# Attention and selective-scan mixer layer with a ternary-weight feed-forward block

A Trainium2 kernel in raw Bass, and a series of changes to it. Each change is traced through the code, then its result is given.

The kernel runs four sequences through 32 slots of mixed attention and state-space work, then runs 16 feed-forward tiles. `schedule()` gives every item a tick, and `order(engine)` sorts all items by tick plus a per-engine lag, so that each engine walks its own list in a fixed order. In a slot, Pool fills a third of `hb` with `dbu`, DVE scans it, DVE or Pool multiplies it by `c_bc`, PE sums four such pieces into PSUM bank `Y_B`, and DVE's `yacc` empties the bank. Attention score units pass through a ring of three PSUM banks. Only counting semaphores order one engine against another, so every wait must name a count that the engine lists can reach.

## The inputs

The reference program's inputs, by name, type and shape:

~~~text
x: float32 [4, 512, 512]
ctx_1024: float32 [4, 512, 256]
L0_attn_w_qkv: float32 [512, 1536]
L0_attn_w_o: float32 [512, 512]
L0_xattn_in_proj_w: float32 [512, 256]
L0_xattn_conv_w: float32 [512, 4]
L0_xattn_conv_b: float32 [512]
L0_xattn_x_proj_w: float32 [48, 512]
L0_xattn_dt_proj_w: float32 [512, 16]
L0_xattn_dt_proj_b: float32 [512]
L0_xattn_A_log: float32 [512, 16]
L0_xattn_D: float32 [512]
L0_ffn_w_fc: float32 [2048, 512]
L0_ffn_w_proj: float32 [512, 2048]
~~~

## The kernel

This version passes the check below. Parts that the changes do not touch are left out, as marked.

~~~python
from contextlib import ExitStack
import concourse.bass as bass
from concourse import mybir
F32 = mybir.dt.float32
F32R = mybir.dt.float32r
BF16 = mybir.dt.bfloat16
ALU = mybir.AluOpType
ACT = mybir.ActivationFunctionType
AX = mybir.AxisListType
P = 128
B, L, DM = 4, 512, 512
NH, HD = 16, 32
HALF = HD // 2
DC, DS, DR, TAPS = 256, 16, 16, 4
FF = 4 * DM
LT = L // P
ET = DM // P
KD = DM // P
KC = DC // P
FT = FF // P
SCALE = float(HD) ** -0.5
EPS = 1e-5
EPS_Q = 1e-6
Q_B = 128.0
MASKED = -1e30
SLOTS = B * 8
SUBS = 4
CH = 256
XF = 7
P_AT = [0, 512, 1024, 896]
P_W = 1280
TICKS = 12
POOL_CH = (1, 3)
def schedule():
    out = []
    def at(slot, tick, *items):
        out.extend((TICKS * slot + tick, item) for item in items)
    def mixer(s):
        if s < SLOTS:
            for k in range(SUBS):
                j = SUBS * s + k
                at(s, 3 * k - 3, ("exp", j), ("dbu", j))
                at(s, 3 * k, ("scan", j))
                at(s, 3 * k + 1, ("ch", j))
                at(s, 3 * k + 3.2, ("y", j))
            at(s, 13, ("yacc", s))
            if s:
                at(s, -12, ("stack", s))
            for n in range(5):
                at(s, n, ("s", s, n))
                at(s, 6.5 + n, ("t", s, n))
            at(s, 5.5, ("mt", s))
            at(s, 12.5, ("pv", s))
            if s % 2:
                n = s // 2
                at(s, 13.2, ("zt", n))
                at(s, 15.5, ("zb", n))
                at(s, 16.6, ("norm", n))
    def before(b):
        s = 8 * (b - 1)
        if b == 0:
            for t in range(LT):
                at(-8, 2 * t, ("xload", b, t), ("ln1a", b, t))
                at(-8, 2 * t + 2, ("ln1b", b, t))
            at(-8, 0, ("cload", b))
            for et in range(ET):
                at(-7, 3 * et, ("inproj", b, et))
                at(-6, et, ("silu", b, et))
            at(-6, 6, ("xproj", b))
            at(-6, 8, *[("bcload", b, 0, k) for k in range(SUBS)])
# ... lines 71 to 73 left out
            gap = 3
        else:
            if b == 1:
                loads = [(0, 4), (0, 4.1), (2, 4.2), (2, 5.2)]
                sums = [(1, 8), (1, 9), (2, 4.5), (2, 5.5)]
                turns = [(2, 4), (2, 5), (2, 6), (2, 7)]
            else:
                loads = [(-1, 4), (-1, 4.1), (0, 10.6), (1, 1.6)]
                sums = [(0, 8 + 3 * t) for t in range(LT)]
# ... lines 83 to 98 left out
        for n, (slot, tick) in enumerate(times["rot"]):
            slot += s if b else 0
            second = tick + (gap if b == 0 else (6, 6, 8, 3)[n])
            at(slot, tick, ("rot", b, n, 0))
            at(slot, second, ("rot", b, n, 1))
            at(slot, second + 1.5, ("hi", b, n))
            at(slot, second + 2.2, ("lo", b, n))
        for et, (slot, tick) in enumerate(times["dt"]):
            slot += s if b else 0
            at(slot, tick, ("dt", b, et))
            at(slot, tick + 1.8, ("delta", b, et))
        for n, (slot, tick) in enumerate(times["v"]):
            at(slot + (s if b else 0), tick, ("v", b, n // 2, n % 2))
        for k in range(SUBS):
            at(8 * b + 3, 3 * k + 3, ("bcload", b, 1, k))
    def after(b):
        s = 8 * (b + 1)
        at(s, 0, ("resid", b))
        for n, (slot, tick) in enumerate(((0, 8), (1, 2), (1, 8), (2, 2))):
            at(s + slot, tick, ("wo", b, n // 2, n % 2))
        at(s + 2, 4, ("ln2a", b))
        at(s + 2, 6, ("ln2b", b))
        for et in range(ET):
            at(s + 4, 9.1 + 0.5 * et, ("gate", b, et))
            at(s + 5 + et // 2, (5.5, 10)[et % 2], ("yt", b, et))
        at(s + 7, 0, ("x2store", b))
    def weights():
        for w, start in ((0, TICKS * (SLOTS - 7)), (1, TICKS * SLOTS)):
            at(0, start, ("fwload", w))
            step = (5, 1.5)[w]
            for c in range(4):
                at(0, start + (12, 7)[w] + step * c, ("wsum", w, c))
            begin = start + (12, 7)[w] + 4 * step
            at(0, begin, ("wtot", w))
            for c in range(4):
                at(0, begin + 2 + (6, 2.5)[w] * c, ("tern", w, c))
    def feed_forward(t):
        s = SLOTS + 1 + t
        at(max(s - 3, SLOTS), 0, ("fxload", t))
        if t == 0:
            at(SLOTS, 1.2, ("xa", t), ("xb", t), ("xc", t))
        else:
            at(s - 2, 3.6, ("xa", t))
            at(s - 2, 5.6, ("xb", t))
            at(s - 2, 7.6, ("xc", t))
        at(s - 1, 8.5, ("xt", t))
        for n in range(4):
            at(s, 2 * n, ("fc", t, n))
            at(s + 1, 2 * n + 1, ("ht", t, n))
        at(s, 8.6, ("hstat", t))
        at(s, 9.4, ("hnmr", t))
        for h in range(2):
            at(s, 9.6 + 0.7 * h, ("hn", t, h))
            at(s, 12 + 0.4 * h, ("hq", t, h))
        at(s, 11.7, ("hscale", t))
        at(s + 1, 9, ("proj", t))
    for s in range(SLOTS):
        mixer(s)
    for b in range(B):
        before(b)
        after(b)
    weights()
    for t in range(B * LT):
        feed_forward(t)
    return out
LAG = {
    "pe": {"ln1b": 0.6, "zt": 0.6},
    "act": {"ln1b": 1.2, "inproj": 0.6, "xproj": 0.6, "dt": 0.6, "v": 0.8, "mt": 0.3, "t": 0.5, "zb": 0.6,
            "xt": 0.6, "fc": 1.2, "ht": 0.9},
    "dve": {"s": 0.5, "inproj": 1.2, "rot": 0.8, "wo": 0.9, "gate": 0.5, "yt": 0.6, "zt": 1.2,
            "wtot": 0.6, "xt": 1.2, "fc": 2.0, "ht": 1.5, "hn": 0.8, "proj": 3.2},
    "pool": {"ln1a": 0.1, "ln2a": 0.4, "xa": 0.1, "xb": 0.1, "hstat": 0.1},
    "sp": {"xproj": 1.0, "lo": 0.5, "proj": 4.0},
}
def order(engine):
    lag = LAG[engine]
    return [item for _, item in sorted(((t + lag.get(i[0], 0), i) for t, i in schedule()), key=lambda x: x[0])]
ORDER = {engine: order(engine) for engine in LAG}
def chunk_uses():
    holds, number, last = [], {}, {}
    for item in ORDER["pe"]:
        kind, *a = item
        if kind not in ("rot", "v", "wo"):
            continue
        key = (kind, a[0], a[1])
        if key not in number:
            number[key] = len(holds)
            holds.append(a[1] + {"rot": 0, "v": 4, "wo": 6}[kind])
        last[number[key]] = item
    return holds, number, last
CHUNK, CHUNK_OF, LAST_USER = chunk_uses()
LOAD_AFTER = {item: c + 2 for c, item in LAST_USER.items() if c + 2 < len(CHUNK)}
EMPTIED_BY = {"ln1b": "act", "inproj": "act", "xproj": "act", "dt": "act", "v": "act", "zb": "act",
              "rot": "dve", "wo": "dve", "yt": "dve", "zt": "dve", "wtot": "dve"}
TASK = {item: n for n, item in enumerate(x for x in ORDER["pe"] if x[0] in EMPTIED_BY)}
FREED = {}
# ... lines 195 to 197 left out
TURNS = [x for x in ORDER["pe"] if x[0] in ("xt", "ht")]
assert all([x for x in ORDER[e] if x[0] in ("xt", "ht")] == TURNS for e in ("act", "dve"))
TURN = {item: n for n, item in enumerate(TURNS)}
SCRATCH = {x[:3]: n for n, x in enumerate(x for x in ORDER["dve"] if x[0] in ("lo", "delta"))}
SCRATCH.update({("rot" if k[0] == "lo" else "dt", *k[1:]): n for k, n in list(SCRATCH.items())})
def scratch_after(item):
    return SCRATCH[item] + 1
def layer_kernel(nc, t_in, out):
    sems = {}
    with ExitStack() as ctx:
        base = [(nc.sbuf_base + 31) // 32 * 32]
        def sb(name, shape, dt=F32):
            size = 4 if dt in (F32, F32R) else 2
            n = size
            for d in shape[1:]:
                n *= d
            at = base[0]
            base[0] += (n + 31) // 32 * 32
            assert base[0] <= nc.sbuf_usable_end, (name, base[0], nc.sbuf_usable_end)
            return nc.alloc_sbuf_tensor_at(name, shape, dt, offset=at)
        def sem(name):
            sems[name] = ctx.enter_context(nc.semaphore(name))
            return sems[name]
# ... lines 221 to 306 left out
        ps = ctx.enter_context(nc.psum_tensor("ps", [P, 8, 512], F32))
        M = [ps[:, 0, :], ps[:, 1, :]]
        R = [ps[:, 2 + n, :] for n in range(3)]
        O_B, Z_B = ps[:, 5, :], ps[:, 6, :]
        Y_B = ps[:, 7, :]
        UP = [ps[:, 2, :], ps[:, 3, :]]
        TR = [ps[:, 4, :], ps[:, 7, :]]
        DOWN = [ps[:, 5, :], ps[:, 6, :]]
        qk_d = nc.dram_tensor("qk_d", [B, 2, NH, 4, HALF, L], F32, kind="Internal").ap()
        bc_d = nc.dram_tensor("bc_d", [B, 2 * DS, L], F32, kind="Internal").ap()
        x2_d = nc.dram_tensor("x2_d", [B, LT, P, DM], F32, kind="Internal").ap()
# ... lines 318 to 324 left out
        hl_stored = sem("hl_stored")
        bc_stored = sem("bc_stored")
        x2_stored = sem("x2_stored")
        pool_set = sem("pool_set")
        a_exp = sem("a_exp")
        a_ready = sem("a_ready")
        pick_ready = sem("pick_ready")
        m_full = sem("m_full")
        m_free = {"act": sem("m_free_act"), "dve": sem("m_free_dve")}
        ln1_var = sem("ln1_var")
        ln1_rstd = sem("ln1_rstd")
        ln1_done = sem("ln1_done")
        conv_done = sem("conv_done")
        u_ready = sem("u_ready")
        sp_ready = sem("sp_ready")
        delta_ready = sem("delta_ready")
        du_ready = sem("du_ready")
        scratch_free = sem("scratch_free")
        rot_done = sem("rot_done")
        hi_ready = sem("hi_ready")
        da_ready = sem("da_ready")
        dbu_ready = sem("dbu_ready")
        scan_done = sem("scan_done")
        ch_done = {"dve": sem("ch_done_dve"), "pool": sem("ch_done_pool")}
        y_done = sem("y_done")
        yacc_done = sem("yacc_done")
        s_full = sem("s_full")
        max_done = sem("max_done")
        m_row_ready = sem("m_row_ready")
        t_full = sem("t_full")
        p_ready = sem("p_ready")
        pv_done = sem("pv_done")
        z_copied = sem("z_copied")
        norm_done = sem("norm_done")
        ln2_var = sem("ln2_var")
        ln2_rstd = sem("ln2_rstd")
        ln2_ready = sem("ln2_ready")
        gate_ready = sem("gate_ready")
        gated = sem("gated")
        act_own = sem("act_own")
        dve_own = sem("dve_own")
        fw_in = [sem("fw_in0"), sem("fw_in1")]
        wsum_ready = sem("wsum_ready")
        tern_done = sem("tern_done")
        xf_in = [sem(f"xf_in{i}") for i in range(XF)]
        fx_var = sem("fx_var")
        fx_pow = sem("fx_pow")
        xq_done = sem("xq_done")
        tr_full = sem("tr_full")
# ... lines 374 to 385 left out
        CONSTS = [
            (ident, t_in["ident"]), (pick_f, t_in["pick"]), (in_w, t_in["in_w"]), (small, t_in["small"]),
            (xp_w, t_in["xp_w"]), (dt_w, t_in["dt_w"]), (cos, t_in["cos"]), (sin, t_in["sin"]),
        ]
        ALL_CONSTS = 16 * len(CONSTS)
        def sub(j):
            return j // 32, j // 16 % 2, j // 4 % 4, j % 4
        def freed(eng, n):
            if n >= 2:
                who, count = FREED[n - 2]
                eng.wait_ge(m_free[who], count)
        def emptied(eng, n):
            who, count = FREED[n]
            eng.wait_ge(m_free[who], count)
        def wait_ch(eng, j):
            mine = "pool" if j % SUBS in POOL_CH else "dve"
            eng.wait_ge(ch_done[mine], sum((i % SUBS in POOL_CH) == (mine == "pool") for i in range(j + 1)))
        def ring_free(r):
            if r >= 3:
                p, n = divmod(r - 3, 11)
                if n < 5:
                    nc.tensor.wait_ge(max_done, 5 * p + n + 1)
                elif n == 5:
                    nc.tensor.wait_ge(m_row_ready, p + 1)
                else:
                    nc.tensor.wait_ge(p_ready, 5 * p + n - 5)
        def slots_over(eng):
            eng.wait_ge(t_full, 5 * SLOTS)
            eng.wait_ge(pv_done, SLOTS)
            eng.wait_ge(y_done, SUBS * SLOTS)
            eng.wait_ge(yacc_done, SLOTS)
        class Own:
            def __init__(self, eng, s):
                self.eng, self.s, self.n = eng, s, 0
            def done(self, ins):
                ins.then_inc(self.s, 1)
                self.n += 1
            def settle(self):
                self.eng.wait_ge(self.s, self.n)
        S_UNITS = [[(0, 3, 0)], [(0, 2, 0), (0, 0, 384)], [(1, 3, 0)], [(1, 2, 0), (1, 0, 384)],
                   [(0, 1, 0), (1, 1, 256)]]
        T_UNITS = [[(0, 0, 0)], [(0, 1, 0), (0, 3, 384)], [(1, 0, 0)], [(1, 1, 0), (1, 3, 384)],
# ... lines 428 to 430 left out
        def _(sp):
            for dst, src in CONSTS:
                sp.dma_start(dst[:], src).then_inc(consts_in, 16)
            def load_chunk(c):
                sp.dma_start(w_ring[:, c % 2], t_in["w_attn"][CHUNK[c]]).then_inc(w_in[c % 2], 16)
            load_chunk(0)
            load_chunk(1)
            for item in ORDER["sp"]:
# ... lines 439 to 474 left out
                elif kind == "stack":
# ... lines 476 to 480 left out
                    for h in range(2):
# ... lines 482 to 484 left out
                        for dst, rows, src in ((q_st, (0, 64), q), (q_st, (64, 128), q), (k_st, (0, 64), k),
                                               (k_st, (64, 96), k[32:64]), (k_st, (96, 128), k[0:32])):
                            sp.dma_start(dst[rows[0]:rows[1], p % 2, h, :].bitcast(F32), src).then_inc(stack_in[p % 2], 16)
                elif kind == "resid":
                    b, = a
# ... lines 490 to 496 left out
                elif kind == "fwload":
# ... lines 498 to 503 left out
                    else:
                        sp.wait_ge(dbu_ready, SUBS * SLOTS)
                        for k in range(2):
                            wait_ch(sp, SUBS * SLOTS - 1 - k)
                    for c in range(4):
                        sp.dma_start(raw[w][:, c, :], t_in[("w_fc", "w_pr")[w]][:, FF * c:FF * c + FF]).then_inc(fw_in[w], 16)
                elif kind == "fxload":
                    t, = a
# ... lines 512 to 514 left out
                    else:
                        sp.wait_ge(t_full, 5 * SLOTS)
                    sp.dma_start(xf[:, t % XF, :], x2_d[t // LT, t % LT]).then_inc(xf_in[t % XF], 16)
                elif kind == "proj":
# ... lines 519 to 524 left out
        def _(pool):
# ... lines 526 to 535 left out
            for kind, *a in ORDER["pool"]:
                if kind == "dbu":
# ... lines 538 to 541 left out
                    if j >= 3:
                        pool.wait_ge(y_done, j - 2)
                    nc.gpsimd.tensor_tensor(hb[:, j % 3], du[:, et, :].unsqueeze(1).to_broadcast([P, 2, L]),
                                            b_bc[:, 2 * k:2 * k + 2, :], ALU.mult).then_inc(dbu_ready, 1)
# ... lines 546 to 573 left out
        def _(act):
# ... lines 575 to 579 left out
            for kind, *a in ORDER["act"]:
# ... lines 581 to 661 left out
                elif kind == "t":
# ... lines 663 to 670 left out
                    else:
                        dst = p_t[:, :, P_AT[2]:P_AT[2] + 256]
                        src = bank.rearrange("p (h n) -> p h n", h=2)
                    nc.scalar.activation(dst, src, ACT.Exp, scale=SCALE).then_inc(p_ready, 1)
                elif kind == "zt":
                    g, = a
# ... lines 677 to 724 left out
        def _(pe):
            pe.wait_ge(consts_in, ALL_CONSTS)
            pe.wait_ge(pool_set, 10)
            def chunk_in(c):
                pe.wait_ge(w_in[c % 2], 16 * (c // 2 + 1))
            for kind, *a in ORDER["pe"]:
# ... lines 731 to 788 left out
                elif kind == "s":
# ... lines 790 to 793 left out
                    for h, i, col in S_UNITS[n]:
                        w = P * (i + 1)
                        nc.tensor.matmul(bank[:, col:col + w], q_st[:, p % 2, h, P * i:P * i + P],
                                         k_st[:, p % 2, h, 0:w], start=True, stop=False)
                        mm = nc.tensor.matmul(bank[:, col + w - P:col + w], ident_b[:], mask_qk[:],
                                              start=False, stop=True)
                    mm.then_inc(s_full, 1)
                elif kind == "mt":
# ... lines 802 to 804 left out
                    for i in range(LT):
                        mm = nc.tensor.transpose(R[(11 * p + 5) % 3][0:2, P * i:P * i + P], m_col[:, i, :], ident[:])
                    mm.then_inc(s_full, 1)
                elif kind == "t":
# ... lines 809 to 813 left out
                    for h, jt, col in T_UNITS[n]:
                        w = L - P * jt
                        nc.tensor.matmul(bank[:, col:col + w], k_st[:, p % 2, h, P * jt:P * jt + P],
                                         q_st[:, p % 2, h, P * jt:L], start=True, stop=False)
                        nc.tensor.matmul(bank[:, col:col + P], ident_b[:], mask_kq[:], start=False, stop=False)
                        mm = nc.tensor.matmul(bank[:, col:col + w], pick[:, h, :], m_row[:, P * jt:L],
                                              start=False, stop=True)
                    mm.then_inc(t_full, 1)
                elif kind == "pv":
                    p, = a
                    b, sb_ = divmod(p, 8)
                    pe.wait_ge(p_ready, 5 * (p + 1))
                    emptied(pe, TASK["v", b, sb_ // 4, 1])
                    if p % 2 == 0 and p:
                        pe.wait_ge(norm_done, p // 2)
                    for jt in range(LT):
                        for h in range(2):
                            head = 2 * sb_ + h
                            rhs = p_t[:, h, P_AT[jt]:P_AT[jt] + L - P * jt]
                            for lhs, bank, quad in ((v_sb[:, jt, HD * head:HD * head + HD], O_B, 2 * (p % 2) + h),
                                                    (ones[:, 0:HD], Z_B, (2 * (p % 2) + h + 2) % 4)):
                                mm = nc.tensor.matmul(bank[HD * quad:HD * quad + HD, P * jt:L], lhs, rhs,
                                                      start=(jt == 0), stop=(jt == LT - 1))
                    mm.then_inc(pv_done, 1)
                elif kind == "y":
                    j, = a
                    wait_ch(pe, j)
                    if j % 4 == 0 and j:
                        pe.wait_ge(yacc_done, j // 4)
                    for m in range(2):
                        mm = nc.tensor.matmul(Y_B, ident[:], hb[:, j % 3, m, :], start=(j % 4 == 0 and m == 0),
                                              stop=(j % 4 == 3 and m == 1))
                    mm.then_inc(y_done, 1)
                elif kind == "wo":
                    b, c, tt = a
                    wc, n = CHUNK_OF[kind, b, c], TASK[(kind, *a)]
                    chunk_in(wc)
                    pe.wait_ge(norm_done, 4 * b + 4)
                    freed(pe, n)
                    for m in range(2):
                        t = 2 * tt + m
                        for g in range(KD):
                            mm = nc.tensor.matmul(M[n % 2][:, CH * m:CH * m + CH], o_t[:, g, P * t:P * t + P],
                                                  w_ring[:, wc % 2, g, :], start=(g == 0), stop=(g == KD - 1))
                    mm.then_inc(m_full, 1)
                elif kind == "zt":
                    g, = a
                    n = TASK[kind, g]
                    pe.wait_ge(z_copied, g + 1)
                    freed(pe, n)
                    for i in range(LT):
                        mm = nc.tensor.transpose(M[n % 2][:, P * i:P * i + P], z_sb[:, P * i:P * i + P], ident[:])
                    mm.then_inc(m_full, 1)
                elif kind == "zb":
                    g, = a
                    n = TASK[kind, g]
                    emptied(pe, TASK["zt", g])
                    freed(pe, n)
                    for i in range(LT):
                        for q in range(4):
                            mm = nc.tensor.matmul(M[n % 2][HD * q:HD * q + HD, P * i:P * i + P],
                                                  z_rec[:, i, q:q + 1].to_broadcast([P, HD]), ident[:],
                                                  start=True, stop=True)
                    mm.then_inc(m_full, 1)
                elif kind == "yt":
# ... lines 879 to 882 left out
                    for lt in range(LT):
                        mm = nc.tensor.transpose(M[n % 2][:, P * lt:P * lt + P],
                                                 y_acc[:, b % 2, et, P * lt:P * lt + P], ident[:])
                    mm.then_inc(m_full, 1)
                elif kind == "wtot":
# ... lines 888 to 890 left out
                    freed(pe, n)
                    nc.tensor.matmul(M[n % 2][:, 0:4], ones[:], w_sum[:, w, :], start=True, stop=True)\
                        .then_inc(m_full, 1)
                elif kind in ("xt", "ht"):
# ... lines 895 to 904 left out
                    else:
                        pe.wait_ge(p_ready, 5 * SLOTS)
                        pe.wait_ge(yacc_done, SLOTS)
                    for d in range(4):
                        mm = nc.tensor.transpose(TR[tr % 2][:, P * d:P * d + P], src[:, P * d:P * d + P], ident[:])
                    mm.then_inc(tr_full, 1)
                elif kind == "fc":
# ... lines 912 to 916 left out
                    for d in range(KD):
                        for m, part in enumerate((xq_hi, xq_lo)):
                            mm = nc.tensor.matmul(UP[n % 2], part[:, t % 2, d, :], t_fc[:, d, 512 * n:512 * n + 512],
                                                  start=(d == 0 and m == 0), stop=(d == KD - 1 and m == 1))
                    mm.then_inc(fc_full, 1)
                elif kind == "proj":
                    t, = a
                    if t >= 2:
                        pe.wait_ge(y_ready, t - 1)
                    else:
                        pe.wait_ge(norm_done, SLOTS // 2)
                    pe.wait_ge(tern_done, 16)
                    pe.wait_ge(tr_free, TURN["ht", t, 3] + 1)
                    for k in range(FT):
                        for m, part in enumerate((hq_hi, hq_lo)):
                            mm = nc.tensor.matmul(DOWN[t % 2], part[:, k, :], t_pr[:, k, :],
                                                  start=(k == 0 and m == 0), stop=(k == FT - 1 and m == 1))
                    mm.then_inc(proj_full, 1)
        @block.vector
        def _(dve):
# ... lines 937 to 940 left out
            dve.wait_ge(a_exp, 1)
            v.tensor_scalar(a_neg[:], a_neg[:], -1.0, None, ALU.mult).then_inc(a_ready, 1)
            def scales(f, w):
                own.done(v.reciprocal(f[:, 9:10], f[:, 8:9]))
                own.done(v.tensor_scalar(f[:, 12:13], f[:, 8:9], gam_q[:, w:w + 1], None, ALU.mult))
                own.settle()
                own.done(v.tensor_scalar(f[:, 10:11], f[:, 9:10], Q_B, None, ALU.mult))
                own.settle()
            for kind, *a in ORDER["dve"]:
                if kind == "scan":
                    j, = a
                    dve.wait_ge(da_ready, j + 1)
                    dve.wait_ge(dbu_ready, j + 1)
                    h = hb[:, j % 3].rearrange("p a n -> p (a n)")
                    v.tensor_tensor_scan(h, da[:, j % 2].rearrange("p a n -> p (a n)"), h, 0.0, ALU.mult, ALU.add)\
                        .then_inc(scan_done, 1)
                elif kind == "ch":
                    j, = a
                    k = j % 4
                    if k in POOL_CH:
                        continue
                    dve.wait_ge(scan_done, j + 1)
                    v.tensor_tensor(hb[:, j % 3], hb[:, j % 3], c_bc[:, 2 * k:2 * k + 2, :], ALU.mult)\
                        .then_inc(ch_done["dve"], 1)
                elif kind == "yacc":
                    n, = a
                    b, half, et = n // 8, n // 4 % 2, n % 4
                    dve.wait_ge(y_done, 4 * n + 4)
                    y = y_acc[:, b % 2, et, :]
                    if half == 0:
                        if b >= 2:
                            dve.wait_ge(m_full, TASK["yt", b - 2, et] + 1)
                        ins = v.scalar_tensor_tensor(out=y, in0=u[:, et, :], scalar=d_skip[:, et, :], in1=Y_B,
                                                     op0=ALU.mult, op1=ALU.add)
                    else:
                        dve.wait_ge(yacc_done, n - 3)
                        ins = v.tensor_tensor(y, y, Y_B, ALU.add)
                    ins.then_inc(yacc_done, 1)
                elif kind == "ln1a":
                    b, t = a
                    i = LT * b + t
                    dve.wait_ge(x_in_s[i % 2], 16 * (i // 2 + 1))
                    own.settle()
                    own.done(v.bn_stats(stats[:, i % 2], x_in[:, i % 2, :]))
                    own.settle()
                    own.done(v.bn_aggr(mv[:, i % 2], stats[:, i % 2]))
                    own.settle()
                    v.tensor_scalar(mv[:, i % 2, 1:2], mv[:, i % 2, 1:2], EPS, None, ALU.add).then_inc(ln1_var, 1)
                elif kind == "ln1b":
                    b, t = a
# ... lines 991 to 994 left out
                elif kind == "inproj":
# ... lines 996 to 998 left out
                    for tap in range(TAPS - 1):
                        if tap:
                            dve.wait_ge(conv_done, 3 * i + tap)
                        v.scalar_tensor_tensor(out=u[:, et, :], in0=x_pad[:, tap:tap + L],
                                               scalar=conv_w[:, et, tap:tap + 1], in1=u[:, et, :],
                                               op0=ALU.mult, op1=ALU.add).then_inc(conv_done, 1)
                elif kind == "delta":
                    b, et = a
# ... lines 1007 to 1034 left out
                elif kind == "rot":
# ... lines 1036 to 1044 left out
                    dve.wait_ge(m_free["dve"], FREED[task][1])
                    v.tensor_tensor(tmp[:, 1, :], tmp[:, 1, :], tmp[:, 2, :], ALU.add).then_inc(rot_done, 1)
                elif kind == "lo":
                    b, n = a
# ... lines 1049 to 1052 left out
                elif kind == "s":
# ... lines 1054 to 1056 left out
                    if n == 4:
                        v.tensor_reduce(m_col[:, 1, :], bank.rearrange("p (h n) -> p h n", h=2), AX.X, ALU.max,
                                        negate=True).then_inc(max_done, 1)
                    else:
                        for h, i, col in S_UNITS[n]:
# ... lines 1062 to 1079 left out
                elif kind == "wo":
# ... lines 1081 to 1084 left out
                    dst = xr[:, 2 * tt:2 * tt + 2, CH * c:CH * c + CH]
                    v.tensor_tensor(dst, M[n % 2].rearrange("p (t n) -> p t n", t=2), dst, ALU.add)\
                        .then_inc(m_free["dve"], 1)
                elif kind == "ln2a":
# ... lines 1089 to 1094 left out
                        own.done(v.bn_aggr(mv2[:, t], stats2[:, t]))
                    own.settle()
                    v.tensor_scalar(ve2[:], mv2[:, :, 1], EPS, None, ALU.add).then_inc(ln2_var, 1)
                elif kind == "ln2b":
                    b, = a
                    dve.wait_ge(ln2_rstd, b + 1)
                    v.scalar_tensor_tensor(out=nmr2[:], in0=mv2[:, :, 0], scalar=-1.0, in1=rstd2[:],
                                           op0=ALU.mult, op1=ALU.mult).then_inc(ln2_ready, 1)
                elif kind == "gate":
                    b, et = a
                    dve.wait_ge(gate_ready, ET * b + et + 1)
                    dve.wait_ge(yacc_done, 8 * b + 4 + et + 1)
                    y = y_acc[:, b % 2, et, :]
                    v.tensor_tensor(y, y, gate[:], ALU.mult).then_inc(gated, 1)
                elif kind == "yt":
                    b, et = a
                    n = TASK[kind, b, et]
                    dve.wait_ge(m_full, n + 1)
                    dst = xr[:, :, P * et:P * et + P]
                    v.tensor_tensor(dst, M[n % 2].rearrange("p (t n) -> p t n", t=LT), dst, ALU.add)\
                        .then_inc(m_free["dve"], 1)
                elif kind == "wsum":
                    w, c = a
                    dve.wait_ge(fw_in[w], 64)
                    v.tensor_reduce(w_sum[:, w, c:c + 1], raw[w][:, c, :], AX.X, ALU.add, apply_absolute_value=True)\
                        .then_inc(wsum_ready, 1)
                elif kind == "wtot":
                    w, = a
                    n = TASK[kind, w]
                    g = gam[:, w:w + 1]
                    dve.wait_ge(m_full, n + 1)
                    v.tensor_reduce(g, M[n % 2][:, 0:4], AX.X, ALU.add).then_inc(m_free["dve"], 1)
                    emptied(dve, n)
                    own.done(v.tensor_scalar(g, g, 1.0 / (DM * FF), None, ALU.mult))
                    own.settle()
                    own.done(v.tensor_scalar(thr[:, w:w + 1], g, EPS_Q, 0.5, ALU.add, ALU.mult))
                    own.done(v.tensor_scalar(nthr[:, w:w + 1], g, EPS_Q, -0.5, ALU.add, ALU.mult))
                    own.done(v.tensor_scalar(gam_q[:, w:w + 1], g, 1.0 / Q_B, None, ALU.mult))
                    own.settle()
                elif kind == "tern":
                    w, c = a
                    n = 4 * w + c
                    dst = (t_fc[:, c, :], t_pr[:, 4 * c:4 * c + 4, :].rearrange("p a n -> p (a n)"))[w]
                    if n:
                        dve.wait_ge(tern_done, 2 * n)
                    v.tensor_scalar(low[:], raw[w][:, c, :], nthr[:, w:w + 1], None, ALU.is_lt).then_inc(tern_done, 1)
                    dve.wait_ge(tern_done, 2 * n + 1)
                    v.scalar_tensor_tensor(out=dst, in0=raw[w][:, c, :], scalar=thr[:, w:w + 1], in1=low[:],
                                           op0=ALU.is_gt, op1=ALU.subtract).then_inc(tern_done, 1)
                elif kind == "xa":
                    t, = a
                    f = fx[:, t % 4]
# ... lines 1147 to 1151 left out
                    own.settle()
                    v.tensor_scalar(f[:, 4:5], f[:, 1:2], EPS, None, ALU.add).then_inc(fx_var, 1)
                elif kind == "xb":
                    t, = a
                    f = fx[:, t % 4]
                    dve.wait_ge(fx_pow, 2 * t + 1)
                    own.done(v.tensor_scalar(f[:, 6:7], f[:, 1:2], f[:, 2:3], f[:, 2:3], ALU.mult, ALU.mult))
                    own.settle()
                    v.tensor_scalar(f[:, 5:6], f[:, 6:7], EPS_Q, None, ALU.add).then_inc(fx_var, 1)
                elif kind == "xc":
                    t, = a
                    f, x = fx[:, t % 4], xq[:, t % 2, :]
# ... lines 1164 to 1176 left out
                elif kind in ("xt", "ht"):
# ... lines 1178 to 1189 left out
                    v.scalar_tensor_tensor(out=dst, in0=TR[tr % 2].rearrange("p (k n) -> p k n", n=P), scalar=-Q_B,
                                           in1=hi.bitcast(F32), op0=ALU.max, op1=ALU.subtract).then_inc(tr_free, 1)
                elif kind == "fc":
                    t, n = a
                    dve.wait_ge(gelu_done, 4 * t + n + 1)
                    own.done(v.bn_stats(st_h[:, t % 2, n], h_sb[:, t % 2, 512 * n:512 * n + 512]))
                elif kind == "hstat":
# ... lines 1197 to 1200 left out
                    own.settle()
                    v.tensor_scalar(f[:, 4:5], f[:, 1:2], EPS_Q, None, ALU.add).then_inc(fh_var, 1)
                elif kind == "hnmr":
                    t, = a
# ... lines 1205 to 1223 left out
                elif kind == "proj":
# ... lines 1225 to 1228 left out
                    v.scalar_tensor_tensor(out=y_out[:, t % 2, :], in0=DOWN[t % 2], scalar=fh[:, t % 4, 12:13],
                                           in1=xf[:, t % XF, :], op0=ALU.mult, op1=ALU.add).then_inc(y_ready, 1)
def constants():
    import numpy as np
    pos = np.arange(L, dtype=np.float32)
    inv = (1.0 / np.float32(10000.0) ** (np.arange(0, HD, 2, dtype=np.float32) / np.float32(HD))).astype(np.float32)
    angle = np.tile((inv[:, None] * pos[None, :]).astype(np.float32), (P // HALF, 1))
    pick = np.zeros((2, 2, P), np.float32)
    pick[0, 0] = pick[1, 1] = 1.0
    return {
        "cos": np.cos(angle).astype(np.float32), "sin": np.sin(angle).astype(np.float32),
        "ident": np.eye(P, dtype=np.float32), "pick": pick,
    }
def kernel(**inputs):
# ... lines 1243 to 1246 left out
    def rows(w):
        return w.reshape(w.shape[0] // P, P, w.shape[1]).transpose(1, 0, 2)
# ... lines 1249 to 1258 left out
    def cols(m):
        return m.reshape(ET, P, -1).transpose(1, 0, 2)
# ... lines 1261 to 1276 left out
    t_in = {k[3:]: nc.dram_tensor(k, v.shape, mybir.dt.from_np(v.dtype), kind="ExternalInput").ap()
            for k, v in arrays.items()}
    out = nc.dram_tensor("out_y", (B, LT, P, DM), F32, kind="ExternalOutput").ap()
# ... lines 1280 to 1283 left out
~~~

## The check

Each version is built for the chip and then run in the instruction-level simulator with its race detector on. The run must end, and the outputs must be finite and agree with the reference within bounds. A version can fail by a data race (a PSUM bank conflict among them), a semaphore race, a deadlock, NaN or inf, wrong values, a read of memory that it has not written, or a refusal by the build. The simulator fills memory that was never written with NaN and refuses most reads of bytes that still belong to an earlier tile.

## Change 1, to the kernel above

~~~diff
--- before.py
+++ after.py
@@ -134,13 +134,10 @@
                 at(0, begin + 2 + (6, 2.5)[w] * c, ("tern", w, c))
     def feed_forward(t):
         s = SLOTS + 1 + t
-        at(max(s - 3, SLOTS), 0, ("fxload", t))
-        if t == 0:
-            at(SLOTS, 1.2, ("xa", t), ("xb", t), ("xc", t))
-        else:
-            at(s - 2, 3.6, ("xa", t))
-            at(s - 2, 5.6, ("xb", t))
-            at(s - 2, 7.6, ("xc", t))
+        at(s - 3, 0, ("fxload", t))
+        at(s - 2, 3.6, ("xa", t))
+        at(s - 2, 5.6, ("xb", t))
+        at(s - 2, 7.6, ("xc", t))
         at(s - 1, 8.5, ("xt", t))
         for n in range(4):
             at(s, 2 * n, ("fc", t, n))
~~~

The change gives tile 0 the same `xa`, `xb` and `xc` ticks as other tiles and drops the `max` that kept `fxload` from coming before `SLOTS`. Two things are to be checked: whether SP's `fxload` wait on `t_full` holds back no load that the remaining slots need, and whether every DVE item that `("xa", 0)` depends on precedes it in `ORDER["dve"]`.

`("fxload", 0)` now stands at 12·30 = 360 and SP waits there with `sp.wait_ge(t_full, 5 * SLOTS)`, that is 160. The last `stack` is also at 12·31 − 12 = 360, but `mixer` emits it first and `sorted` is stable, so it precedes. The last `bcload` is at 336. The slots lose no load.

`("xa", 0)` now stands at 12·31 + 3.6 = 375.6 in `ORDER["dve"]`. It takes the statistics of the tile that `fxload` brings, whose arrival `xf_in[0]` marks. DVE's `s` units of slot 31, with lag 0.5, stand at 372.5 to 376.5, so `("s", 31, 4)` is behind `xa`. The last `yacc`, at 385, is behind it too.

The circle closes in slot 31. DVE holds at `xa` for the load with `max_done` at 159. SP holds the load until `t_full` is 160; it is 155. PE's five `t` units stand behind `mt`, which transposes `m_col[:, i, :]`. `m_col[:, 1, :]` is written by `("s", 31, 4)`, behind `xa`.

Verdict: it deadlocks.

Result: the version deadlocked.

~~~text
DeadlockException: Deadlock detected!
simulate(): machine quiescent with 8 timeline(s) still parked — deadlock:
  Core 0: PE waits for DVE, DVE waits for SP, SP waits for PE.
  Core 0: PE is stuck at I-8370 (EventSemaphore, just before kernel.py:803): max_done (Sem142) is 159 and must be >= 160. DVE I-12251 (TensorReduce, kernel.py:1055) would add 1, but comes 4 instructions after I-12244, where DVE is stuck.
  Core 0: DVE is stuck at I-12244 (EventSemaphore, just before kernel.py:1146): xf_in0 (Sem160) is 0 and must be >= 16. SP I-844 (DMACopy, kernel.py:514) would add 16, but SP is stuck at it; 2 more instructions would add to it.
[cut]
~~~

## Change 2, to the kernel above

~~~diff
--- before.py
+++ after.py
@@ -42,8 +42,9 @@
                 at(s, 3 * k - 3, ("exp", j), ("dbu", j))
                 at(s, 3 * k, ("scan", j))
                 at(s, 3 * k + 1, ("ch", j))
-                at(s, 3 * k + 3.2, ("y", j))
-            at(s, 13, ("yacc", s))
+                at(s, 3 * k + 2.6, ("pair", j))
+                at(s, 3 * k + 4.2, ("y", j))
+            at(s, 14, ("yacc", s))
             if s:
                 at(s, -12, ("stack", s))
             for n in range(5):
@@ -346,6 +347,7 @@
         dbu_ready = sem("dbu_ready")
         scan_done = sem("scan_done")
         ch_done = {"dve": sem("ch_done_dve"), "pool": sem("ch_done_pool")}
+        pair_done = sem("pair_done")
         y_done = sem("y_done")
         yacc_done = sem("yacc_done")
         s_full = sem("s_full")
@@ -962,6 +964,11 @@
                     dve.wait_ge(scan_done, j + 1)
                     v.tensor_tensor(hb[:, j % 3], hb[:, j % 3], c_bc[:, 2 * k:2 * k + 2, :], ALU.mult)\
                         .then_inc(ch_done["dve"], 1)
+                elif kind == "pair":
+                    j, = a
+                    wait_ch(dve, j)
+                    v.tensor_tensor(hb[:, j % 3, 0, :], hb[:, j % 3, 0, :], hb[:, j % 3, 1, :], ALU.add)\
+                        .then_inc(pair_done, 1)
                 elif kind == "yacc":
                     n, = a
                     b, half, et = n // 8, n // 4 % 2, n % 4
~~~

The change schedules and implements a DVE `pair` step that adds half 1 of `hb` into half 0, and moves `y` and `yacc` one tick later. Two things are to be checked: whether the `y` matmuls add each half of `hb` into `Y_B` exactly once and ordered after `pair`, and whether the last `yacc` precedes `("xa", 0)` in `ORDER["dve"]`.

The `y` branch is unchanged: after `wait_ch(pe, j)` it issues matmuls for `m` 0 and 1 over `hb[:, j % 3, m, :]`. The new `pair` also begins with `wait_ch(dve, j)` and writes half 0 plus half 1 into half 0. For `j = 0` both are released by the same event, `ch_done["dve"]` reaching 1. `pair` then increments `pair_done`, but PE's `y` does not wait for it.

Ticks 2.6 and 4.2 fix positions inside each engine's own list only. The Trainium skill, "Trainium Architecture — The Big Picture", says that engines run in parallel and synchronize only through semaphores. PE's read of half 0 therefore races DVE's write to it, already in slot 0. Where the write lands first, half 1 enters `Y_B` twice, so a chip is harmed too.

The last `yacc` moves to 12·31 + 14 = 386 while `("xa", 0)` stays at 385.2, so that order is inverted as well. That inversion lies at the end of slot 31, far behind the first race.

Verdict: it fails with a data race.

Result: the version failed with a data race.

~~~text
RaceCondition: Single-core race (core 0)
READ(hb_108) without proper synchronization with prior op WRITE(hb_108) which is DVE instruction #64, but this READ is only synchronized with DVE instructions through #62.
Prior Instruction I-10415 : DVE TensorTensor wait:S[ch_done_dve]>=1 out=[dt.float32@hb_108_set:[[3072, 128], [1, 512]]] in=[dt.float32@hb_108_set:[[3072, 128], [1, 512]], dt.float32@hb_108_set+512:[[3072, 128], [1, 512]]] op=AluOpType.add  update:S[pair_done]++1
Current Instruction I-4100 :  PE Matmult wait:S[ch_done_dve]>=1 out=[dt.float32@ps_set+3584:[[4096, 128], [1, 512]]] in=[dt.float32@hb_108_set:[[3072, 128], [1, 512]], dt.float32@ident_49_set:[[128, 128], [1, 128]]] start_tensor_calc=True stop_tensor_calc=False tile_size=(128, 128) tile_position=(0, 0) 
~~~

## Change 3, to the kernel above

~~~diff
--- before.py
+++ after.py
@@ -42,8 +42,9 @@
                 at(s, 3 * k - 3, ("exp", j), ("dbu", j))
                 at(s, 3 * k, ("scan", j))
                 at(s, 3 * k + 1, ("ch", j))
-                at(s, 3 * k + 3.2, ("y", j))
-            at(s, 13, ("yacc", s))
+                at(s, 3 * k + 2.6, ("pair", j))
+                at(s, 3 * k + 4.2, ("y", j))
+            at(s, 14, ("yacc", s))
             if s:
                 at(s, -12, ("stack", s))
             for n in range(5):
@@ -136,7 +137,7 @@
         s = SLOTS + 1 + t
         at(max(s - 3, SLOTS), 0, ("fxload", t))
         if t == 0:
-            at(SLOTS, 1.2, ("xa", t), ("xb", t), ("xc", t))
+            at(SLOTS, 2.3, ("xa", t), ("xb", t), ("xc", t))
         else:
             at(s - 2, 3.6, ("xa", t))
             at(s - 2, 5.6, ("xb", t))
@@ -346,6 +347,7 @@
         dbu_ready = sem("dbu_ready")
         scan_done = sem("scan_done")
         ch_done = {"dve": sem("ch_done_dve"), "pool": sem("ch_done_pool")}
+        pair_done = sem("pair_done")
         y_done = sem("y_done")
         yacc_done = sem("yacc_done")
         s_full = sem("s_full")
@@ -837,13 +839,11 @@
                     mm.then_inc(pv_done, 1)
                 elif kind == "y":
                     j, = a
-                    wait_ch(pe, j)
+                    pe.wait_ge(pair_done, j + 1)
                     if j % 4 == 0 and j:
                         pe.wait_ge(yacc_done, j // 4)
-                    for m in range(2):
-                        mm = nc.tensor.matmul(Y_B, ident[:], hb[:, j % 3, m, :], start=(j % 4 == 0 and m == 0),
-                                              stop=(j % 4 == 3 and m == 1))
-                    mm.then_inc(y_done, 1)
+                    nc.tensor.matmul(Y_B, ident[:], hb[:, j % 3, 0, :], start=(j % 4 == 0), stop=(j % 4 == 3))\
+                        .then_inc(y_done, 1)
                 elif kind == "wo":
                     b, c, tt = a
                     wc, n = CHUNK_OF[kind, b, c], TASK[(kind, *a)]
@@ -962,6 +962,11 @@
                     dve.wait_ge(scan_done, j + 1)
                     v.tensor_tensor(hb[:, j % 3], hb[:, j % 3], c_bc[:, 2 * k:2 * k + 2, :], ALU.mult)\
                         .then_inc(ch_done["dve"], 1)
+                elif kind == "pair":
+                    j, = a
+                    wait_ch(dve, j)
+                    v.tensor_tensor(hb[:, j % 3, 0, :], hb[:, j % 3, 0, :], hb[:, j % 3, 1, :], ALU.add)\
+                        .then_inc(pair_done, 1)
                 elif kind == "yacc":
                     n, = a
                     b, half, et = n // 8, n // 4 % 2, n % 4
~~~

The change adds a scheduled DVE `pair` step that sums the halves of `hb`, reduces `y` to one matmul waiting on `pair_done`, and moves `y`, `yacc` and tile 0's `xa`, `xb` and `xc` later. Two things are to be checked: whether `pair` runs after `ch` and before its `hb` slot is refilled, and whether the last `yacc` precedes `("xa", 0)` in `ORDER["dve"]`.

With 12s + 3k = 3j, `ch` of `j` stands at 3j + 1, `pair` at 3j + 2.6 and `y` at 3j + 4.2. `pair` calls `wait_ch(dve, j)`, which waits on the DVE or the Pool count according to `POOL_CH`, so both halves hold finished products. Its increments come in order of `j`, and `pe.wait_ge(pair_done, j + 1)` therefore admits `y` after its own `pair`. Pool refills the slot with `dbu` of j + 3, which waits for `y_done` of j + 1, hence for that `y` and the `pair` before it. It stands at 3j + 6, after both. One matmul per `j`, with `start=(j % 4 == 0)`, adds each sum once.

The last `y` is at 385.2, the last `yacc` at 12·31 + 14 = 386, and the trio at 12·32 + 2.3 = 386.3. `LAG["dve"]` delays neither kind, so `yacc` precedes `("xa", 0)`. The next slot's first `y`, at 12s + 16.2, also follows the `yacc` at 12s + 14 that it waits for. Every such wait points back.

Verdict: it passes the check.

Result: the version passed the check.

## Change 4, to the kernel above

~~~diff
--- before.py
+++ after.py
@@ -1116,7 +1116,8 @@
                 elif kind == "wsum":
                     w, c = a
                     dve.wait_ge(fw_in[w], 64)
-                    v.tensor_reduce(w_sum[:, w, c:c + 1], raw[w][:, c, :], AX.X, ALU.add, apply_absolute_value=True)\
+                    src = (t_fc[:, c, :], t_pr[:, 4 * c:4 * c + 4, :].rearrange("p a n -> p (a n)"))[w]
+                    v.tensor_reduce(w_sum[:, w, c:c + 1], src.bitcast(F32), AX.X, ALU.add, apply_absolute_value=True)\
                         .then_inc(wsum_ready, 1)
                 elif kind == "wtot":
                     w, = a
~~~

The change makes `wsum` reduce an F32 view of `t_fc` or `t_pr` in place of `raw[w]`, keeping the wait on `fw_in`. Two things are to be checked: whether the bitcast view covers the same number of elements per partition as `raw[w][:, c, :]`, and whether those bytes hold the loaded weights when `wsum` runs, ahead of `tern`.

`fwload` copies `FF` = 2048 columns into each `raw[w][:, c, :]`. `t_fc[:, c, :]` is read by `fc` in four pieces of 512, and `t_pr[:, 4 * c:4 * c + 4, :]` is four rows of 512, so each source also spans 2048 elements. An F32 view keeps that number for four-byte elements; the count is not what decides.

The wait `dve.wait_ge(fw_in[w], 64)` covers four DMAs of 16, and all four name `raw[w]` as their destination. `t_fc` and `t_pr` are the `dst` of `tern`, which compares `raw[w]` with `thr` and `nthr`. Those come from `wtot`, which sums `w_sum`, the output of `wsum`. So `wsum` for `w` 0 and `c` 0 reads `t_fc` before `tern` can have written it.

Either `t_fc` has bytes of its own, not yet written, or it shares bytes that still belong to an earlier tile, such as `raw[w]`. The version fails the check in both cases. Only where those bytes are those of `raw[w]`, in the same layout, would a chip still see the weights.

Verdict: it reads memory that it has not written, or goes out of bounds.

Result: the version read memory that it had not written, or went out of bounds.

~~~text
RuntimeError: Attempt to read data for sbuf tensor t_fc_98 (id: 55) accessed memory that's potentially conflicting with
  - raw_fc_97 (line 217, 
~~~
